# A change to a kernel

A Trainium2 kernel in raw Bass. Each change is traced through the code before it is run; then its result is given, and at the end why.

## The inputs

The reference program's inputs, by name, type and shape:

~~~text
L0_attn_x: float32 [16, 512, 128]
L0_attn_Wq: float32 [128, 128]
L0_attn_bq: float32 [128]
L0_attn_Wk: float32 [128, 128]
L0_attn_bk: float32 [128]
L0_attn_Wv: float32 [128, 128]
L0_attn_bv: float32 [128]
L0_attn_Wo: float32 [128, 128]
L0_attn_bo: float32 [128]
L0_ffn_gate_w: float32 [8, 128]
L0_ffn_w1: float32 [8, 512, 128]
L0_ffn_w2: float32 [8, 128, 512]
L0_ffn_w3: float32 [8, 512, 128]
~~~

## The kernel

This version passes the check below. Parts that the changes do not touch are left out, as marked.

~~~python
from contextlib import ExitStack
import numpy as np
import concourse.bass as bass
from concourse import mybir
P = 128
NB, L, D = 16, 512, 128
NH = 16
DK = D // NH
NT = NB * L
QC = L // P
HG = 4
NG = NH // HG
# ... lines 13 to 18 left out
E, F = 8, 512
# ... lines 20 to 31 left out
EPS = 1e-5
# ... lines 33 to 35 left out
def layer(nc, xT, x, wqT, wkT, wvT, woT, bq, bk, bv, bo, gateT, w1T, w3T, w2T, out):
    f32, bf16, i32 = mybir.dt.float32, mybir.dt.bfloat16, mybir.dt.int32
    ALU, ACT, AXX = mybir.AluOpType, mybir.ActivationFunctionType, mybir.AxisListType.X
# ... lines 39 to 46 left out
    with ctx:
        def sb(name, shape, dt=f32):
            return ctx.enter_context(nc.sbuf_tensor(name + "_sb", shape, dt))
        def sem(name):
            return ctx.enter_context(nc.semaphore(name))
# ... lines 52 to 75 left out
        VE = [sb(f"values{n}", [P, QC, NH, VW]) for n in range(2)]
        notkey0 = sb("notkey0", [P, 1])
        warm = sb("warm", [P, 1])
        rowmax = [sb(f"rowmax{n}", [P, HG * QC]) for n in range(2)]
        negmax = [sb(f"negmax{n}", [HG * QC, P]) for n in range(2)]
        negmax_parts = [sb(f"negmax_parts{n}", [HG * QC, MR, P], bf16) for n in range(2)]
        TN = sb("TN", [P, NG, L // VW, VW])
        recips = sb("recips", [P, 3, NG * QC * HG])
        T1, T2 = (sb(n, [P, NG, L // VW, DK]) for n in ("T1", "T2"))
        attn = sb("attn", [P, L // VW, NG, DK])
        attnT = sb("attnT", [D, L])
# ... lines 87 to 93 stand in the diff
        eoff = sb("eoff", [P, E])
        top = sb("top", [P, 2, QC])
        mags = sb("magnitudes", [P, QC, E])
        rank = sb("rank", [P, QC])
        H = sb("H", [P, 2, QC, E])
        Hs = sb("Hs", [P, QC, E])
        place = sb("place", [P, QC, E])
        dist = sb("dist", [P, 2, QC, E])
        absl = sb("absl", [P, QC, E])
        factor = sb("factor", [P, 2, QC, E])
        kept = sb("kept", [P, 2, QC, E])
        expd = sb("expd", [P, 2, QC, E])
        wsum = sb("wsum", [P, 2, QC])
        prefix = sb("prefix", [P, 2, QC, E])
        offs = sb("offs", [P, QC + 1, E])
        pos = [sb(f"pos{n}", [P, 2, QC], i32) for n in range(2)]
        dest = sb("dest", [P, 2, QC])
        XE = [sb(f"sent{n}", [P, QC, 2, ROW]) for n in range(2)]
        padrow = sb("padrow", [P, ROW])
        partition = sb("partition", [P, 1])
        tile_no = sb("tile_no", [1, TILES])
        table_words = maxima_sb[1][0:1, :, :].rearrange("p n q -> p (n q)").bitcast(f32)
        table_at = [0]
        def table(words):
            first = table_at[0]
            table_at[0] += words
            return table_words[:, first:table_at[0]]
        expert, row0, woff, tile_step = (table(TILES) for n in range(4))
# ... lines 122 to 171 left out
        s_pre, s_logits, s_mags = sem("gate_sum_step"), sem("logits_done"), sem("magnitudes_done")
# ... lines 173 to 177 left out
        s_cleared = sem("values_and_rows_cleared")
        s_parts_stored, STORES = [sem(f"{n}_parts_stored") for n in "qk"], (16, 16 * 3)
        s_qk_loaded, UNIT_LOADS = [sem(f"qk_loaded{n}") for n in range(2 * NG)], 16 * 2
        s_maxima_in, MAXIMA_LOADS = [sem(f"maxima_operands_loaded{n}") for n in range(MB)], 16 * 2 * 2
        s_v_step = sem("values_without_key0")
        s_mx_ready, s_mx_done = sem("mx_ready"), sem("mx_done")
        s_m_split, s_m_split_step = sem("m_split"), sem("m_split_step")
        s_m_loaded = [sem(f"m_loaded{n}") for n in range(2)]
        s_ring_ready, s_ring_done = sem("ring_ready"), sem("ring_done")
        s_pv_ready, s_acc_drained = sem("pv_ready"), sem("acc_drained")
        s_norm, s_at = sem("norm_step"), sem("attn_transposed")
# ... lines 189 to 194 stand in the diff
        s_w13, s_w2 = sem("expert_weights_in"), sem("expert_weights_out")
        s_xg = [sem(f"xg_loaded{n}") for n in range(RING)]
        s_xb_in = [sem(f"row_blocks_loaded{n}") for n in range(BRING)]
        s_turned = sem("rows_turned")
        s_up, s_lin, s_silu, s_h = sem("up_ready"), sem("lin_ready"), sem("silu_done"), sem("h_done")
        s_w_copied = sem("tile_weights_copied")
        s_y_ready, s_y = sem("y_ready"), sem("y_drained")
        s_y_out = [sem(f"y_scattered{n}") for n in range(YRING)]
        s_f_in = [sem(f"final_loaded{n}") for n in range(FRING)]
        s_f_step, s_f_rstd, s_f_sum = sem("final_step"), sem("final_rstd"), sem("final_sum")
        s_f_norm = sem("final_norm")
        s_f_stored = [sem(f"final_stored{n}") for n in range(RRING)]
        s_f_vareps = sem("final_vareps")
        UNITS, STEPS = NB * NG, 2 * QC
        PERIODS = range(-2, NB * NG)
        def is_unit(u):
            return 0 <= u < UNITS
        def is_seq(b):
            return 0 <= b < NB
        BEHIND = {(0, 3): ("k1", 2), (1, 3): ("v0", 1), (1, 5): ("v1", 1), (1, 7): ("px", -2),
                  (2, 5): ("wo0", -1), (2, 7): ("wo1", -1), (3, 3): ("q0", 3), (3, 5): ("q1", 3), (3, 7): ("k0", 3)}
# ... lines 216 to 223 stand in the diff
            ring_count += 1
        for p in PERIODS:
            for k in range(STEPS):
                if is_unit(p):
                    ring_at["st", p, 2 * k] = ring_count
                    ring_at["st", p, 2 * k + 1] = ring_count + 1
                    ring_count += 2
                if k == 1 and is_unit(p + 1):
                    ring_at["mT", p + 1] = ring_count
                    ring_count += 1
                if (p, k) in ONCE:
                    ring_at[ONCE[p, k]] = ring_count
                    ring_count += 1
                if p > -2 and (p % NG, k) in BEHIND:
                    name, off = BEHIND[p % NG, k]
                    if is_seq(p // NG + off):
# ... lines 240 to 261 left out
        def score_queries(b, g):
            return q_parts_d[b % 2, :, :, HG * g * L:HG * (g + 1) * L].rearrange("t d q -> (t d) q")\
                .unsqueeze(1).to_broadcast([PARTS * DK, PARTS, HG * L])
# ... lines 265 to 280 left out
            return (s_first_split, 8 - which) if b == 0 else (s_split, split_no(b, which) + 1)
        def halves(t):
            return HALVES if t < FULL else 1
        def rows_in(t):
            return s_xg[t % RING], 16 * (t // RING + 1)
        def blocks_in(t):
            return s_xb_in[t % BRING], 16 * (P // VW) * (t // BRING + 1)
        def blocks(t):
            return XB[t % BRING][:, 0:P * halves(t)]
        def rows_out(t):
            return s_y_out[t % YRING], 16 * sum(halves(n) for n in range(t % YRING, t + 1, YRING))
# ... lines 292 to 298 stand in the diff
            def load_xT(b):
                if is_seq(b - 2):
                    sp.wait_ge(s_ring_ready, ring_at["v1", b - 2] + 1)
                sp.dma_start(xT_sb[b % 2][:, :], xT[:, b * L:(b + 1) * L]).then_inc(s_xT[b % 2], 16)
            load_xT(0)
            sp.dma_start(wk_sb[:, :], wkT).then_inc(s_weights_qk, 16)
            load_xT(1)
            for dst, src in ((wvg_sb[:, 0:D], wvT), (gate_sb[:, :], gateT)):
                sp.dma_start(dst, src).then_inc(s_weights, 16)
            for j in range(HG):
                sp.dma_start(wo_sb[VW * j:VW * (j + 1), :],
                             woT.rearrange("(g j d) n -> j g d n", j=HG, d=DK)[j]).then_inc(s_weights, 16)
            sp.dma_start(bv_sb[:, :], bv.to_broadcast([P, D])).then_inc(s_weights, 16)
            sp.dma_start(bo_sb[:, :], bo.to_broadcast([P, D])).then_inc(s_weights, 16)
            def by_head(planes):
                return planes.rearrange("t d (h q) -> (d h) t q", q=L)
            def load_x(b):
                if is_seq(b - 1):
                    sp.wait_ge(s_ysum, b)
                sp.dma_start(x_sb[:, :, :], x_b[b]).then_inc(s_x, 16)
            def store_parts(b, which):
                sp.wait_ge(*split_done(b, which))
                if is_seq(b - 2):
# ... lines 322 to 387 left out
            for p in PERIODS[1:]:
# ... lines 389 to 391 left out
                if g == 1 and is_seq(b - 1):
                    load_x(b - 1)
                if g == 1 and is_seq(b + 2):
# ... lines 395 to 403 left out
                if UNITS - 2 * NG < p <= UNITS - NG:
                    load_weights(p - 1, s_w13, (W1, w1T), (W3, w3T))
                elif p > UNITS - NG:
# ... lines 407 to 414 left out
            sp.wait_ge(s_pv_ready, UNITS - NG)
            sp.wait_ge(s_mx_ready, QC * UNITS)
# ... lines 417 to 433 left out
            for t in range(TILES + 2):
                if t == 2:
                    load_weights(UNITS - 1, s_w2, (W2, w2T))
# ... lines 437 to 449 left out
            sp.wait_ge(s_pv_ready, UNITS)
# ... lines 451 to 468 left out
        def _(pe):
# ... lines 470 to 511 left out
            def behind(name, b):
# ... lines 513 to 532 left out
                elif name in ("v0", "v1"):
                    for i in range(QC // 2):
                        c = QC // 2 * int(name[1:]) + i
                        last = nc.tensor.matmul(bank[:, (D + E) * i:(D + E) * (i + 1)], xT_sb[b % 2][:, P * c:P * (c + 1)],
                                                wvg_sb[:, :], start=True, stop=True)
                elif name in ("wo0", "wo1"):
                    pe.wait_ge(s_at, b + 1)
                    if b == 0:
                        pe.wait_ge(s_ring_done, ring_at["gw", 0] + 1)
                    for i in range(QC // 2):
                        c = QC // 2 * int(name[2:]) + i
# ... lines 544 to 550 stand in the diff
                last.then_inc(s_ring_ready, 1)
            pe.wait_ge(s_pool_const, 1)
            spare = ones[:, :].bitcast(bf16)
            for n in range(WARMING[0]):
                nc.tensor.matmul(acc_ps[:, 0, 0:2 * P], spare[:, 0:P], spare[:, :], start=True, stop=True)
            for what in BEFORE:
                behind(*what)
            for n in range(WARMING[1]):
                nc.tensor.matmul(acc_ps[:, 0, 0:2 * P], spare[:, 0:P], spare[:, :], start=True, stop=True)
            for p in PERIODS:
                b, g = divmod(p, NG)
                for k in range(STEPS):
# ... lines 563 to 582 left out
                    if p > -2 and (g, k) in BEHIND:
                        name, off = BEHIND[g, k]
                        if is_seq(b + off):
# ... lines 586 to 625 left out
            def beside(t, place):
                if t == 0:
                    for c in (0, 1) if place == 0 else (2, 3):
                        values(UNITS - 1, c)
                if (t, place) in TAIL_RING:
                    behind(*TAIL_RING[t, place])
            pe.wait_ge(s_mx_done, QC * UNITS)
# ... lines 633 to 653 left out
        def _(act):
# ... lines 655 to 673 left out
            def behind(name, b):
# ... lines 675 to 678 left out
                if name in ("q0", "q1", "k0", "k1"):
# ... lines 680 to 682 left out
                    done = nc.scalar.activation(full[which][:, half(name)], bank[:, 0:L // 2], ACT.Identity,
                                                bias=(bq_sb, bk_sb)[which][:, 0:1])
                elif name == "gc":
                    nc.scalar.activation(wvg_sb[:, D:D + E], bank[:, 0:E], ACT.Copy)
                    done = nc.scalar.activation(ysum[:, 0:2, :], bank[:, P:3 * P].rearrange("p (n d) -> p n d", n=2), ACT.Copy)
                elif name == "gw":
                    nc.scalar.activation(wog_sb[:, D:D + E], bank[:, 0:E], ACT.Copy)
                    done = nc.scalar.activation(bog_sb[:, :], bank[:, E:2 * E], ACT.Copy)
                elif name in ("v0", "v1"):
                    chunks = slice(QC // 2 * int(name[1:]), QC // 2 * (int(name[1:]) + 1))
# ... lines 693 to 699 left out
                    nc.scalar.activation(xgate[b % 3][:, chunks, :], rows[:, :, D:D + E], ACT.Copy)
                    done = nc.scalar.activation(VE[b % 2][:, chunks, :, DK:2 * DK],
                                                rows[:, :, 0:D].rearrange("p c (h d) -> p c h d", h=NH), ACT.Copy)
                elif name in ("wo0", "wo1"):
                    chunks = slice(QC // 2 * int(name[2:]), QC // 2 * (int(name[2:]) + 1))
# ... lines 705 to 707 left out
                    done = nc.scalar.activation(attn_out[:, chunks, :], bank[:, 0:QC // 2 * (D + E)]
                                                .rearrange("p (c d) -> p c d", c=QC // 2), ACT.Copy)
                elif name == "px":
                    done = nc.scalar.activation(prefix[:, :, :, :], bank[:, 0:2 * QC * E]
                                                .rearrange("p (s c e) -> p s c e", s=2, c=QC), ACT.Copy)
                done.then_inc(s_ring_done, 1)
            def magnitudes(b):
                act.wait_ge(s_logits, b + 1)
                if b > 0:
                    act.wait_ge(s_rt, RT * b)
                nc.scalar.activation(mags[:, :, :], LL[:, 0, :, :], ACT.Abs).then_inc(s_mags, 1)
            def routing_exp(b):
                act.wait_ge(s_rt, RT * b + 8)
# ... lines 721 to 727 stand in the diff
                if t >= 2:
                    act.wait_ge(s_lin, 2 * (t - 1))
                if t == FIRST:
                    act.wait_ge(s_tab_done, 3)
                expert = act.value_load(woff_i[0:1, t:t + 1], min_val=0, max_val=(E - 1) * F)
                for to, held in ((W1T, W1), (W3T, W3)):
                    nc.scalar.activation(to[t % 2], held[:, bass.ds(expert, F)], ACT.Copy, scale=2.0)\
                      .then_inc(s_w_copied, 1)
            for what in BEFORE:
                behind(*what)
            act.wait_ge(*first_stored(0))
            for r in range(2):
                nc.scalar.dma_start(maxima_rows(QM, 0, r), maxima_queries(0)).then_inc(maxima_in(0)[0], 16)
            for p in PERIODS:
                b, g = divmod(p, NG)
                for k in range(STEPS):
# ... lines 744 to 750 left out
                    if p > -2 and (g, k) in BEHIND:
                        name, off = BEHIND[g, k]
                        if is_seq(b + off):
                            behind(name, b + off)
                    if g == 0 and k % 2 == 1 and is_seq(b - 2):
                        normed_rows(b - 2, k // 2)
                    if (g, k) == (0, 2) and is_seq(b - 2):
                        magnitudes(b - 2)
                    if (g, k) == (0, 6) and is_seq(b - 2):
                        routing_exp(b - 2)
                    if (p, k) == (UNITS - 1, 5):
# ... lines 762 to 765 left out
            for t in range(TILES):
# ... lines 767 to 772 left out
                if t == 0:
                    act.wait_ge(s_pv_ready, UNITS - 1)
# ... lines 775 to 783 left out
                for place in range(2):
                    if (t, place) in TAIL_RING:
                        behind(*TAIL_RING[t, place])
# ... lines 787 to 796 left out
        def _(dve):
# ... lines 798 to 800 left out
            def lead(which):
# ... lines 802 to 805 left out
                V.tensor_tensor(exact[:, :], exact[:, :], parts[:, 0, :], ALU.subtract).then_inc(s_first_split, 1)
                dve.wait_ge(s_first_split, n + 2)
                V.tensor_copy(parts[:, 1, :], exact[:, :]).then_inc(s_first_split, 1)
            def rest(which):
                exact, parts = full[which], qk_parts[which]
                dve.wait_ge(s_first_split, 6 + (which == 0))
                V.tensor_tensor(parts[:, 2, :], exact[:, :], parts[:, 1, :], ALU.subtract).then_inc(s_first_split, 1)
# ... lines 813 to 817 left out
            def maxima(u, c):
# ... lines 819 to 822 left out
                V.tensor_reduce(rowmax[u % 2][:, :].rearrange("p (j c) -> p j c", c=QC)[:, :, c], mx_ps[:, :, :], axis=AXX,
                                op=ALU.max, negate=True).then_inc(s_mx_done, 1)
            def sums_by_query(u):
                b, g = divmod(u, NG)
                if g == 0 and b > 0:
                    dve.wait_ge(s_norm, NORM * (b - 1) + 7)
# ... lines 829 to 831 left out
            def second_sums(b):
                dve.wait_ge(s_acc_drained, NG * (b + 1))
                dve.wait_ge(s_norm, NORM * b)
                V.scalar_tensor_tensor(out=recips[:, 1, :], in0=SUMS[:, :, 2 * DK], scalar=1e-9, in1=SUMS[:, :, 2 * DK + 1],
                                       op0=ALU.mult, op1=ALU.max).then_inc(s_norm, 1)
            def reciprocals(b):
                dve.wait_ge(s_norm, NORM * b + 2)
                V.reciprocal(recips[:, 0, :], recips[:, 0, :]).then_inc(s_norm, 1)
            def attn_to_rows(b):
                dve.wait_ge(s_norm, NORM * (b + 1))
                if b > 0:
                    dve.wait_ge(s_ring_ready, ring_at["wo1", b - 1] + 1)
# ... lines 844 to 857 stand in the diff
                return x.unsqueeze(2).to_broadcast([P, QC, E])
            def per_choice(x):
                return x.unsqueeze(1).to_broadcast([P, 2, QC, E])
            def route(rb, step):
                par = rb % 2
                def rt(n):
                    dve.wait_ge(s_rt, RT * rb + n)
                if step in (0, 6):
                    if step == 0:
                        dve.wait_ge(s_logits, rb + 1)
                    rt(step)
                    s = step // 6
                    done = V.tensor_reduce(top[:, s, :], LL[:, s, :, :], axis=AXX, op=ALU.max)
                elif step in (1, 7):
                    rt(step)
                    s = step // 6
                    done = V.scalar_tensor_tensor(out=dist[:, s, :, :], in0=LL[:, s, :, :], scalar=-1.0,
                                                  in1=per_chunk(top[:, s, :]), op0=ALU.mult, op1=ALU.add)
                elif step in (2, 8):
                    rt(step)
                    done = V.scalar_tensor_tensor(out=absl[:, :, :], in0=dist[:, step // 6, :, :], scalar=0.0,
                                                  in1=rev[:, :, :], op0=ALU.is_equal, op1=ALU.mult)
                elif step in (3, 9):
                    rt(step)
                    done = V.tensor_reduce(rank[:, :], absl[:, :, :], axis=AXX, op=ALU.max)
                elif step in (4, 10):
                    rt(step)
                    done = V.tensor_tensor(H1 if step == 4 else H2, absl[:, :, :], per_chunk(rank[:, :]), ALU.is_equal)
                elif step == 5:
# ... lines 887 to 922 stand in the diff
            def tb(ins):
                step_of_tab[0] += 1
                ins.then_inc(s_tab, 1)
                dve.wait_ge(s_tab, step_of_tab[0])
            def whole_tiles(n, rows):
                tb(V.tensor_copy(tabi[:, :], n))
                tb(V.tensor_scalar(tabi[:, :], tabi[:, :], rows.bit_length() - 1, None, ALU.logical_shift_right))
                tb(V.tensor_copy(tiles, tabi[:, :]))
            def running_sum():
                of, into = padded[:, 0, :], padded[:, 1, :]
                tb(V.tensor_copy(of[:, E:2 * E], tiles))
                for shift in (1, 2):
                    tb(V.tensor_tensor(into[:, E:2 * E], of[:, E:2 * E], of[:, E - shift:2 * E - shift], ALU.add))
                    of, into = into, of
                tb(V.tensor_tensor(cum, of[:, E:2 * E], of[:, E - 4:2 * E - 4], ALU.add))
            def tile_places(first, last):
                ge, gn = tile_by_expert(first, last)
                which = slice(first, last)
                def by_tile(x):
                    return x.unsqueeze(1).to_broadcast([1, last - first, E])
                tb(V.tensor_scalar(move, tiles, -1.0, None, ALU.mult))
                tb(V.tensor_tensor(move, move, start, ALU.subtract))
                tb(V.tensor_tensor(move[:, 0:E - 1], move[:, 0:E - 1], start[:, 1:E], ALU.add))
                tb(V.tensor_tensor(ge, tile_no[:, 0:last - first].unsqueeze(2).to_broadcast([1, last - first, E]),
                                   by_tile(cum), ALU.is_ge))
                tb(V.tensor_reduce(expert[:, which], ge, axis=AXX, op=ALU.add))
            def tile_steps(first, last):
                ge, gn = tile_by_expert(first, last)
                no = tile_step[:, 0:last - first]
                tb(V.tensor_tensor(gn, ge, move.unsqueeze(1).to_broadcast([1, last - first, E]), ALU.mult))
                tb(V.tensor_reduce(no, gn, axis=AXX, op=ALU.add))
            def tile_rows(first, last, rows):
                which = slice(first, last)
                no = tile_step[:, 0:last - first]
                tb(V.tensor_tensor(no, tile_no[:, 0:last - first], no, ALU.add))
                tb(V.tensor_tensor(no, no, start[:, 0:1].to_broadcast([1, last - first]), ALU.add))
                tb(V.tensor_scalar(row0[:, which], expert[:, which], float(REGION), None, ALU.mult))
                tb(V.scalar_tensor_tensor(out=row0[:, which], in0=no, scalar=float(rows), in1=row0[:, which],
                                          op0=ALU.mult, op1=ALU.add))
                tb(V.tensor_copy(row0_i[:, which], row0[:, which]))
                tb(V.tensor_scalar(woff[:, which], expert[:, which], float(E - 1), float(F), ALU.min, ALU.mult))
                V.tensor_copy(woff_i[:, which], woff[:, which]).then_inc(s_tab_done, 1)
            def take(n):
                tb(V.tensor_scalar(upto, cum, float(n), None, ALU.min))
                tb(V.tensor_tensor(upto[:, 1:E], upto[:, 1:E], cum[:, 0:E - 1], ALU.subtract))
                tb(V.tensor_scalar(upto, upto, 0.0, None, ALU.max))
                tb(V.tensor_tensor(taken, taken, upto, ALU.add))
            def first_tables():
                dve.wait_ge(*stored(NB - 1, 0))
                dve.wait_ge(s_offs, OFFS * ROUTED + 1)
# ... lines 973 to 975 left out
                tb(V.tensor_tensor(cnt, offs[0:1, 0, :], eoff[0:1, :], ALU.subtract))
                whole_tiles(cnt, TK)
                running_sum()
                tile_places(0, FIRST)
            def full_by_expert():
                tb(V.tensor_tensor(cnt, offs[0:1, QC, :], eoff[0:1, :], ALU.subtract))
                whole_tiles(cnt, TK)
                tb(V.tensor_tensor(tiles, tiles, taken, ALU.subtract))
                tb(V.tensor_copy(start, taken))
                running_sum()
            def rest_by_expert():
                tb(V.tensor_scalar_add(cnt, cnt, float(P - 1)))
                whole_tiles(cnt, P)
# ... lines 989 to 995 stand in the diff
                    if k == 0 and is_unit(p - 2):
                        sums_by_query(p - 2)
                    if k % 2 == 0 and is_unit(p + 2):
                        maxima(p + 2, k // 2)
                    if is_seq(b - 1):
                        if (g, k) == (1, 0):
                            second_sums(b - 1)
                        elif (g, k) == (1, 2):
                            reciprocals(b - 1)
                        elif (g, k) == (2, 2):
# ... lines 1006 to 1014 stand in the diff
                    if is_seq(b - 2) and (g, k) in ROUTE and (p, k) not in LAST_ROUTES:
                        for step in ROUTE[g, k]:
                            route(b - 2, step)
                    if (g, k) == (3, 0) and is_seq(b - 1):
                        ln_stats(b - 1, range(0, 2))
                    if (p, k) == (UNITS - 2, 2):
                        first_tables()
                    if (p, k) == (UNITS - 1, 6):
                        for at in LAST_ROUTES:
                            for step in ROUTE[at[0] % NG, at[1]]:
                                route(NB - 3, step)
                        take(FIRST)
            def tail(t):
                if t == 0:
                    for step in range(0, 9):
                        route(NB - 2, step)
                    sums_by_query(UNITS - 2)
# ... lines 1032 to 1055 stand in the diff
                elif t == 22:
                    full_by_expert()
                elif t == 24:
                    tile_places(FIRST, FULL)
                    tile_steps(FIRST, FULL)
                elif t == 26:
                    tile_rows(FIRST, FULL, TK)
                elif t == 28:
                    take(FULL - FIRST)
                elif t == 30:
                    rest_by_expert()
# ... lines 1067 to 1079 left out
            for t in range(TILES + 1):
# ... lines 1081 to 1086 left out
                if is_tile(t - 1):
# ... lines 1088 to 1091 left out
                    for w in range(halves(t - 1)):
                        at = TK * ((t - 1) % 2) + D * w
                        row = XG[(t - 1) % RING][:, w, :]
                        last = V.scalar_tensor_tensor(out=YO[(t - 1) % YRING][:, w, :], in0=y_ps[:, at:at + D],
                                                      scalar=row[:, D + 1:D + 2], in1=row[:, 0:D],
                                                      op0=ALU.mult, op1=ALU.add)
                    last.then_inc(s_y, 1)
                if is_tile(t):
                    dve.wait_ge(s_silu, t + 1)
                    n = P * halves(t)
                    for s in range(2):
                        part = slice(FC // 2 * s, FC // 2 * (s + 1))
                        dve.wait_ge(s_lin, 2 * t + s + 1)
                        V.tensor_tensor(HH[t % 2][:, part, 0:n], lin_ps[:, part, 0:n], SG[t % 2][:, part, 0:n], ALU.mult)\
                         .then_inc(s_h, 1)
            for b in range(NB):
# ... lines 1108 to 1115 left out
                for c in range(QC):
                    dve.wait_ge(s_f_step, 2 * QC * b + c + 1)
                    V.bn_aggr(f_meanvar[:, n, c, :], f_stats[:, n, c, :]).then_inc(s_f_step, 1)
                dve.wait_ge(s_f_step, 2 * QC * (b + 1))
                V.tensor_scalar(f_vareps[:, n, :], f_meanvar[:, n, :, 1], EPS, None, ALU.add)\
                 .then_inc(s_f_vareps, 1)
        @block.gpsimd
        def _(pool):
# ... lines 1124 to 1134 left out
            cst(G.tensor_scalar(centre[:, :], ident[:, :], -1.0 / D, 2.0, ALU.add, ALU.mult))
# ... lines 1136 to 1140 left out
            cst(G.tensor_scalar(eoff[:, :], eoff[:, :], 64.0, None, ALU.mult))
# ... lines 1142 to 1151 left out
            def split_negmax(u):
# ... lines 1153 to 1157 left out
                G.tensor_tensor(negmax_parts[u % 2][:, 1, :], negmax[u % 2][:, :], negmax_parts[u % 2][:, 0, :],
                                ALU.subtract).then_inc(s_m_split, 1)
            def split_lead(b, which):
# ... lines 1161 to 1168 left out
                G.tensor_tensor(exact[:, :], exact[:, :], parts[:, 0, :], ALU.subtract).then_inc(s_split_step, 1)
            def split_rest(b, which):
# ... lines 1171 to 1175 left out
                G.tensor_tensor(parts[:, 2, :], exact[:, :], parts[:, 1, :], ALU.subtract).then_inc(s_split, 1)
            def values_with_bias(b):
# ... lines 1178 to 1181 left out
                G.tensor_tensor(VEb[:, :, :, 0:DK], VEb[:, :, :, DK:2 * DK],
                                bv_sb[:, :].rearrange("p (h d) -> p h d", h=NH).unsqueeze(1)
                                           .to_broadcast([P, QC, NH, DK]), ALU.add).then_inc(s_v_step, 1)
            def values_without_key0(b):
                VEb = VE[b % 2]
                pool.wait_ge(s_v_step, 3 * b + 1)
                G.tensor_scalar(VEb[:, 0, :, DK:2 * DK], VEb[:, 0, :, 0:DK], notkey0[:, 0:1], None,
                                ALU.mult).then_inc(s_v_step, 1)
# ... lines 1190 to 1195 left out
            def per_head(n):
                return recips[:, n, :].unsqueeze(2).to_broadcast([P, NG * L // VW, DK])
            def product_of_sums(b):
                pool.wait_ge(s_norm, NORM * b + 1)
                G.tensor_tensor(product, second, z, ALU.mult).then_inc(s_norm, 1)
            def normalise_second(b):
                pool.wait_ge(s_norm, NORM * b + 3)
                G.tensor_tensor(inverse2, product, z, ALU.mult).then_inc(s_norm, 1)
                pool.wait_ge(s_norm, NORM * b + 4)
                G.tensor_tensor(product, product, second, ALU.mult).then_inc(s_norm, 1)
                G.tensor_tensor(by_head(T2), SUMS[:, :, DK:2 * DK], per_head(2), ALU.mult).then_inc(s_norm, 1)
            def normalise_first(b):
                pool.wait_ge(s_norm, NORM * b + 6)
                G.tensor_tensor(by_head(T1), SUMS[:, :, 0:DK], per_head(0), ALU.mult).then_inc(s_norm, 1)
            def normalised_sum(b):
                pool.wait_ge(s_norm, NORM * b + 7)
                if b > 0:
                    pool.wait_ge(s_at, b)
                G.tensor_tensor(attn[:, :, :, :].rearrange("p c g d -> p g c d"), T1[:, :, :, :], T2[:, :, :, :],
                                ALU.add).then_inc(s_norm, 1)
            def add_bo(b):
# ... lines 1217 to 1219 left out
                G.tensor_tensor(x_sb[:, :, :], x_sb[:, :, :],
                                bo_sb[:, :].unsqueeze(1).to_broadcast([P, QC, D]), ALU.add).then_inc(s_xb, 1)
            def residual(b):
                pool.wait_ge(s_ring_done, ring_at["wo1", b] + 1)
                if b > 0:
                    pool.wait_ge(s_logits, b)
                G.tensor_tensor(pregate[:, :, :], attn_out[:, :, D:D + E], xgate[b % 3][:, :, :], ALU.add)\
                 .then_inc(s_pre, 1)
                pool.wait_ge(s_xb, b + 1)
                if b > 0:
                    pool.wait_ge(s_sent_step, SENT_STEPS * b)
                G.tensor_tensor(ysum[:, :, :], attn_out[:, :, 0:D], x_sb[:, :, :], ALU.add).then_inc(s_ysum, 1)
            def inverse_deviation(b):
                pool.wait_ge(s_ln, LN * (b + 1))
                if b > 0:
# ... lines 1235 to 1256 stand in the diff
                G.tensor_copy(second, first).then_inc(s_sent_step, 1)
                G.tensor_copy(XE[b % 2][:, :, :, D].bitcast(i32).rearrange("p c s -> p s c"), dest[:, :, :])\
                 .then_inc(s_sent_step, 1)
                pool.wait_ge(s_sent_step, SENT_STEPS * b + QC + 2)
# ... lines 1261 to 1268 stand in the diff
                    pool.wait_ge(s_offs, OFFS * b)
                G.tensor_copy(offs[:, 0, :], offs[:, QC, :] if b > 0 else eoff[:, :]).then_inc(s_offs, 1)
# ... lines 1271 to 1276 stand in the diff
                for c in chunks:
                    G.indirect_dma_start(rows_d, bass.IndirectOffsetOnAxis(ap=pos[b % 2][:, s, c:c + 1], axis=0),
                                         XE[b % 2][:, c, s, :], None).then_inc(s_scattered, 16)
            def store_spare_rows():
                r = E * REGION
                G.dma_start(rows_d[r:r + E * TK, :].rearrange("(e p) w -> p e w", p=P),
                            padrow[:, :].unsqueeze(1).to_broadcast([P, E * HALVES, ROW])).then_inc(s_scattered, 16)
            def clear(n):
                cst(G.memset(VE[n][:, :, :, :], 0.0))
                cst(G.memset(VE[n][:, :, :, 2 * DK:2 * DK + 2], 1.0))
                cst(G.tensor_scalar(VE[n][:, 0, :, 2 * DK + 1], VE[n][:, 0, :, 2 * DK + 1], notkey0[:, 0:1],
                                    None, ALU.mult))
                G.memset(XE[n][:, :, :, :], 0.0).then_inc(s_cleared, 1)
            def beside_reduction(p, w):
                if is_unit(p + 2):
                    pool.wait_ge(s_mx_ready, QC * (p + 2) + w + 1)
            def chunk(n):
                return n // QC, range(n % QC, n % QC + 1)
            def scatter_chunk(b, n):
                if is_seq(b):
# ... lines 1297 to 1304 left out
            beside_reduction(-1, 1)
# ... lines 1306 to 1308 left out
            for p in PERIODS[2:]:
# ... lines 1310 to 1312 left out
                if g == 0:
                    beside_reduction(p, 0)
                    if is_seq(b + 2):
                        split_lead(b + 2, 0)
                    beside_reduction(p, 1)
# ... lines 1318 to 1320 left out
                    beside_reduction(p, 2)
                    if is_seq(b + 2):
                        split_rest(b + 2, 0)
                    beside_reduction(p, 3)
                    if is_seq(b + 2):
                        split_lead(b + 2, 1)
                    scatter_chunk(b - 3, 1)
                elif g == 1:
                    beside_reduction(p, 0)
                    if is_seq(b - 2):
                        finish_sent(b - 2)
                    scatter_chunk(b - 3, 2)
                    beside_reduction(p, 1)
                    if is_unit(p + 1):
                        split_negmax(p + 1)
                    if is_seq(b - 1):
# ... lines 1337 to 1345 stand in the diff
                elif g == 2:
                    beside_reduction(p, 0)
                    if is_seq(b - 1):
                        normalised_sum(b - 1)
                    scatter_chunk(b - 3, 5)
                    beside_reduction(p, 1)
                    if is_unit(p + 1):
                        split_negmax(p + 1)
                    if is_seq(b - 2):
                        count_rows(b - 2)
                    beside_reduction(p, 2)
                    if is_seq(b + 2):
                        split_rest(b + 2, 1)
                    scatter_chunk(b - 3, 6)
                    beside_reduction(p, 3)
                    if is_seq(b - 1):
                        add_bo(b - 1)
                    scatter_chunk(b - 3, 7)
                else:
                    beside_reduction(p, 0)
                    if is_seq(b - 1):
                        residual(b - 1)
                    beside_reduction(p, 1)
                    if is_unit(p + 1):
                        split_negmax(p + 1)
                    if is_seq(b + 1):
                        values_with_bias(b + 1)
# ... lines 1373 to 1379 stand in the diff
                        for s in range(2):
# ... lines 1381 to 1386 stand in the diff
                    product_of_sums(b)
                    normalise_second(b)
                    normalise_first(b)
                    normalised_sum(b)
                elif t == 2:
                    count_rows(b - 1)
                elif t == 4:
                    finish_sent(b - 1)
                elif t == 5:
                    residual(b)
                elif t == 7:
# ... lines 1398 to 1406 left out
            for t in range(TILES):
                tail(t)
                pool.wait_ge(s_y, t + 1)
                for w in range(halves(t)):
                    G.indirect_dma_start(y_d, bass.IndirectOffsetOnAxis(
                        ap=XG[t % RING][:, w, D:D + 1].bitcast(i32), axis=0), YO[t % YRING][:, w, :], None,
                        bounds_check=2 * NT - 1, oob_is_err=False).then_inc(s_y_out[t % YRING], 16)
            for b in range(NB):
# ... lines 1415 to 1418 left out
                G.tensor_scalar(f_negmean[:, n, :], f_meanvar[:, n, :, 0], -1.0, None, ALU.mult).then_inc(s_f_rstd, 1)
# ... lines 1420 to 1422 left out
                G.tensor_tensor(f_shift[:, n, :], f_negmean[:, n, :], f_rstd[:, n, :], ALU.mult).then_inc(s_f_rstd, 1)
# ... lines 1424 to 1453 left out
~~~

## The check

Each version is built for the chip and then run in the instruction-level simulator with its race detector on. The run must end, and the outputs must be finite and agree with the reference within bounds. A version can fail by a data race, a semaphore race, a deadlock, NaN or inf, wrong values, a read of memory that it has not written, or a refusal by the build. The simulator fills memory that was never written with NaN and refuses most reads of bytes that still belong to an earlier tile.

## Change 1, to the kernel above

~~~diff
--- before.py
+++ after.py
@@ -87,7 +87,7 @@
         attn_out = sb("attn_out", [P, QC, D + E])
         ysum = sb("ysum", [P, QC, D])
         stats = sb("stats", [P, QC, 6])
-        meanvar = sb("meanvar", [P, QC, 2])
+        twice_mean, twice_var, apart, apart2 = (sb(n, [P, QC]) for n in ("twice_mean", "twice_var", "apart", "apart2"))
         minushalf, rstd, shift = (sb(n, [P, QC]) for n in ("minushalf", "rstd", "shift"))
         LL = sb("logits", [P, 2, QC, E])
         rev = sb("rev", [P, QC, E])
@@ -189,6 +189,8 @@
         s_xb, s_ysum = sem("x_plus_bo"), sem("residual_sum")
         s_ln, s_rstd = sem("ln_step"), sem("rstd_done")
         s_rt, s_expd, s_offs = sem("route_step"), sem("expd_done"), sem("offsets_step")
+        s_chosen, s_larger = sem("chosen_halves_added"), sem("larger_magnitudes")
+        s_place, s_places = sem("place_added"), sem("places_by_choice")
         s_sent_step, s_scattered = sem("sent_x"), sem("scattered")
         s_tab, s_tab_done = sem("table_step"), sem("table_done")
         s_ends, s_pad = sem("expert_ends"), sem("padding_stored")
@@ -216,8 +218,8 @@
         BEFORE = (("q0", 0), ("q1", 0), ("k0", 0), ("k1", 0))
         ONCE = {(-2, 1): ("gc", 0), (-2, 2): ("gw", 0), (-2, 3): ("v0", 0), (-2, 4): ("v1", 0), (-2, 5): ("q0", 1),
                 (-2, 6): ("q1", 1), (-2, 7): ("k0", 1), (-1, 0): ("k1", 1)}
-        ROUTE = {(0, 0): range(0, 3), (0, 2): range(3, 6), (0, 4): range(6, 9), (1, 0): range(9, 10), (1, 4): range(10, 13),
-                 (2, 0): range(13, 16), (2, 4): range(16, 19), (3, 0): range(19, 20)}
+        ROUTE = {(0, 0): range(0, 3), (0, 2): range(3, 6), (0, 4): range(6, 9), (1, 0): range(9, 10), (1, 4): range(10, 12),
+                 (2, 0): range(12, 14), (2, 4): range(14, 16)}
         ring_at, ring_count = {}, 0
         for what in BEFORE:
             ring_at[what] = ring_count
@@ -292,7 +294,7 @@
         def is_tile(t):
             return 0 <= t < TILES
         SPARE, SENT = 16, 16 * 2 * QC
-        NORM, LN, RT, SENT_STEPS, OFFS = 8, 2 * QC, 20, QC + 3, QC + 1
+        NORM, LN, RSTD, RT, SENT_STEPS, OFFS = 8, QC, 9, 16, QC + 3, QC + 1
         block = ctx.enter_context(nc.Block())
         @block.sync
         def _(sp):
@@ -544,7 +546,7 @@
                         last = nc.tensor.matmul(bank[:, (D + E) * i:(D + E) * (i + 1)], attnT[:, P * c:P * (c + 1)],
                                                 wog_sb[:, :], start=True, stop=True)
                 elif name == "px":
-                    pe.wait_ge(s_rt, RT * b + 12)
+                    pe.wait_ge(s_chosen, b + 1)
                     nc.tensor.matmul(bank[:, 0:QC * E], upper[:, :], Hs[:, :, :], start=True, stop=True)
                     last = nc.tensor.matmul(bank[:, QC * E:2 * QC * E], ones[:, :], Hs[:, :, :],
                                             start=True, stop=True)
@@ -721,7 +723,7 @@
                 nc.scalar.activation(expd[:, :, :, :], dist[:, :, :, :], ACT.Exp, scale=-1.0).then_inc(s_expd, 1)
             def normed_rows(b, c):
                 if c == 0:
-                    act.wait_ge(s_rstd, 4 * (b + 1))
+                    act.wait_ge(s_rstd, RSTD * (b + 1))
                 nc.scalar.activation(XE[b % 2][:, c, 0, 0:D], ysum[:, c, :], ACT.Identity, scale=rstd[:, c:c + 1],
                                      bias=shift[:, c:c + 1]).then_inc(s_sent_step, 1)
             def copy_weights(t):
@@ -844,14 +846,10 @@
                 V.transpose(attnT[:, :], attn[:, :, :, :].rearrange("p c g d -> p (c g d)")).then_inc(s_at, 1)
             def ln_stats(b, chunks):
                 dve.wait_ge(s_ysum, b + 1)
+                if b > 0:
+                    dve.wait_ge(s_rstd, RSTD * (b - 1) + 3)
                 for c in chunks:
                     V.bn_stats(stats[:, c, :], ysum[:, c, :]).then_inc(s_ln, 1)
-            def ln_moments(b, chunks):
-                if b > 0:
-                    dve.wait_ge(s_rstd, 4 * b)
-                for c in chunks:
-                    dve.wait_ge(s_ln, LN * b + c + QC)
-                    V.bn_aggr(meanvar[:, c, :], stats[:, c, :]).then_inc(s_ln, 1)
             H1, H2 = H[:, 0, :, :], H[:, 1, :, :]
             L1, L2 = LL[:, 0, :, :], LL[:, 1, :, :]
             def per_chunk(x):
@@ -887,36 +885,23 @@
                     rt(step)
                     done = V.scalar_tensor_tensor(out=L2, in0=H1, scalar=-BIG, in1=L1, op0=ALU.mult, op1=ALU.add)
                 elif step == 11:
-                    rt(step)
-                    done = V.tensor_tensor(Hs[:, :, :], H1, H2, ALU.add)
-                elif step == 12:
-                    dve.wait_ge(s_mags, rb + 1)
-                    done = V.tensor_tensor(factor[:, :, :, :], per_choice(mags[:, :, :]),
-                                           top[:, :, :].unsqueeze(3).to_broadcast([P, 2, QC, E]), ALU.max)
-                elif step == 13:
-                    rt(step)
+                    dve.wait_ge(s_larger, rb + 1)
                     done = V.scalar_tensor_tensor(out=kept[:, :, :, :], in0=factor[:, :, :, :], scalar=JITTER2,
                                                   in1=dist[:, :, :, :], op0=ALU.mult, op1=ALU.is_ge)
-                elif step == 14:
+                elif step == 12:
                     rt(step)
                     dve.wait_ge(s_expd, rb + 1)
                     done = V.tensor_tensor(factor[:, :, :, :], kept[:, :, :, :], expd[:, :, :, :], ALU.mult)
-                elif step == 15:
+                elif step == 13:
                     rt(step)
                     done = V.tensor_reduce(wsum[:, :, :], factor[:, :, :, :], axis=AXX, op=ALU.add)
-                elif step == 16:
+                elif step == 14:
                     rt(step)
                     if is_seq(rb - 2):
                         dve.wait_ge(s_scattered, SPARE + SENT * (rb - 1))
                     done = V.reciprocal(XE[par][:, :, :, D + 1].rearrange("p c s -> p s c"), wsum[:, :, :])
-                elif step == 17:
-                    dve.wait_ge(s_offs, OFFS * (rb + 1))
-                    done = V.tensor_tensor(place[:, :, :], prefix[:, 0, :, :], offs[:, 0:QC, :], ALU.add)
-                elif step == 18:
-                    rt(step)
-                    done = V.tensor_tensor(factor[:, :, :, :], H[:, :, :, :], per_choice(place[:, :, :]), ALU.mult)
-                elif step == 19:
-                    rt(step)
+                elif step == 15:
+                    dve.wait_ge(s_places, rb + 1)
                     done = V.tensor_reduce(pos[par][:, :, :], factor[:, :, :, :], axis=AXX, op=ALU.max)
                 done.then_inc(s_rt, 1)
             step_of_tab = [0]
@@ -989,7 +974,7 @@
                 tb(V.tensor_scalar(start, taken, float(HALVES), None, ALU.mult))
                 tb(V.tensor_tensor(tiles, tiles, start, ALU.subtract))
                 running_sum()
-            LAST_ROUTES = ((UNITS - 2, 4), (UNITS - 1, 0))
+            LAST_ROUTES = ((UNITS - 2, 4),)
             for p in PERIODS:
                 b, g = divmod(p, NG)
                 for k in range(STEPS):
@@ -1006,9 +991,6 @@
                             attn_to_rows(b - 1)
                         elif (g, k) == (3, 2):
                             ln_stats(b - 1, range(2, 4))
-                            ln_moments(b - 1, range(0, 1))
-                        elif (g, k) == (3, 4):
-                            ln_moments(b - 1, range(1, 4))
                     if (p, k) == (UNITS - 1, 0):
                         tile_steps(0, FIRST)
                         tile_rows(0, FIRST, TK)
@@ -1032,24 +1014,22 @@
                 elif t == 1:
                     sums_by_query(UNITS - 1)
                     second_sums(NB - 1)
-                    for step in range(9, 14):
+                    for step in range(9, 12):
                         route(NB - 2, step)
                 elif t == 2:
                     reciprocals(NB - 1)
-                    for step in range(14, 17):
+                    for step in range(12, 15):
                         route(NB - 2, step)
                 elif t == 4:
-                    for step in range(17, 20):
-                        route(NB - 2, step)
+                    route(NB - 2, 15)
                     attn_to_rows(NB - 1)
                 elif t == 7:
                     ln_stats(NB - 1, range(QC))
-                    ln_moments(NB - 1, range(QC))
                 elif t in (12, 13):
-                    for step in range(0, 8) if t == 12 else range(8, 14):
+                    for step in range(0, 8) if t == 12 else range(8, 12):
                         route(NB - 1, step)
                 elif t in (15, 19):
-                    for step in range(14, 17) if t == 15 else range(17, 20):
+                    for step in range(12, 15) if t == 15 else range(15, 16):
                         route(NB - 1, step)
                 elif t == 20:
                     V.tensor_copy(end_i[:, :], offs[0:1, QC, :]).then_inc(s_ends, 1)
@@ -1235,22 +1215,30 @@
                     pool.wait_ge(s_sent_step, SENT_STEPS * (b - 1) + QC)
                 if b >= 2:
                     pool.wait_ge(s_scattered, SPARE + SENT * (b - 1))
-                G.tensor_scalar(rstd[:, :], meanvar[:, :, 1], EPS, 4.0, ALU.add, ALU.mult).then_inc(s_rstd, 1)
-                pool.wait_ge(s_rstd, 4 * b + 1)
+                n = RSTD * b
+                G.tensor_tensor(twice_mean[:, :], stats[:, :, 1], stats[:, :, 4], ALU.add).then_inc(s_rstd, 1)
+                G.tensor_tensor(twice_var[:, :], stats[:, :, 2], stats[:, :, 5], ALU.add).then_inc(s_rstd, 1)
+                G.tensor_tensor(apart[:, :], stats[:, :, 1], stats[:, :, 4], ALU.subtract).then_inc(s_rstd, 1)
+                pool.wait_ge(s_rstd, n + 3)
+                G.tensor_scalar(twice_var[:, :], twice_var[:, :], 4.0 / D, 4.0 * EPS, ALU.mult, ALU.add).then_inc(s_rstd, 1)
+                G.tensor_tensor(apart2[:, :], apart[:, :], apart[:, :], ALU.mult).then_inc(s_rstd, 1)
+                pool.wait_ge(s_rstd, n + 5)
+                G.tensor_tensor(rstd[:, :], twice_var[:, :], apart2[:, :], ALU.add).then_inc(s_rstd, 1)
+                pool.wait_ge(s_rstd, n + 6)
                 pool.wait_ge(s_pre, 2 * b + 1)
                 G.tensor_tensor(pregate[:, :, :], pregate[:, :, :],
                                 bog_sb[:, :].unsqueeze(1).to_broadcast([P, QC, E]), ALU.add).then_inc(s_pre, 1)
                 G.tensor_tensor(rstd[:, :], rstd[:, :], minushalf[:, :], ALU.pow).then_inc(s_rstd, 1)
-                pool.wait_ge(s_rstd, 4 * b + 2)
+                pool.wait_ge(s_rstd, n + 7)
                 pool.wait_ge(s_pre, 2 * b + 2)
                 if b > 0:
                     pool.wait_ge(s_rt, RT * b)
                     pool.wait_ge(s_mags, b)
                 G.tensor_tensor(LL[:, 0, :, :], pregate[:, :, :],
                                 rstd[:, :].unsqueeze(2).to_broadcast([P, QC, E]), ALU.mult).then_inc(s_logits, 1)
-                G.tensor_tensor(shift[:, :], meanvar[:, :, 0], rstd[:, :], ALU.mult).then_inc(s_rstd, 1)
-                pool.wait_ge(s_rstd, 4 * b + 3)
-                G.tensor_scalar(shift[:, :], shift[:, :], -1.0, None, ALU.mult).then_inc(s_rstd, 1)
+                G.tensor_tensor(shift[:, :], twice_mean[:, :], rstd[:, :], ALU.mult).then_inc(s_rstd, 1)
+                pool.wait_ge(s_rstd, n + 8)
+                G.tensor_scalar(shift[:, :], shift[:, :], -0.5, None, ALU.mult).then_inc(s_rstd, 1)
             def finish_sent(b):
                 first, second = XE[b % 2][:, :, 0, 0:D], XE[b % 2][:, :, 1, 0:D]
                 pool.wait_ge(s_sent_step, SENT_STEPS * b + QC)
@@ -1261,8 +1249,6 @@
                 G.tensor_scalar(dest[:, :, :], dest[:, :, :], float(L), None, ALU.add).then_inc(s_sent_step, 1)
             def count_rows(b):
                 pool.wait_ge(s_ring_done, ring_at["px", b] + 1)
-                if b > 0:
-                    pool.wait_ge(s_rt, RT * (b - 1) + 18)
                 if b == ROUTED + 1:
                     pool.wait_ge(s_tab_done, 1)
                 if b > 0:
@@ -1271,6 +1257,20 @@
                 for c in range(QC):
                     pool.wait_ge(s_offs, OFFS * b + 1 + c)
                     G.tensor_tensor(offs[:, c + 1, :], offs[:, c, :], prefix[:, 1, c, :], ALU.add).then_inc(s_offs, 1)
+                pool.wait_ge(s_offs, OFFS * (b + 1))
+                G.tensor_tensor(place[:, :, :], prefix[:, 0, :, :], offs[:, 0:QC, :], ALU.add).then_inc(s_place, 1)
+                pool.wait_ge(s_place, b + 1)
+                pool.wait_ge(s_rt, RT * b + 14)
+                G.tensor_tensor(factor[:, :, :, :], H[:, :, :, :], place[:, :, :].unsqueeze(1).to_broadcast([P, 2, QC, E]),
+                                ALU.mult).then_inc(s_places, 1)
+            def larger_magnitudes(b):
+                pool.wait_ge(s_mags, b + 1)
+                pool.wait_ge(s_rt, RT * b + 7)
+                G.tensor_tensor(factor[:, :, :, :], mags[:, :, :].unsqueeze(1).to_broadcast([P, 2, QC, E]),
+                                top[:, :, :].unsqueeze(3).to_broadcast([P, 2, QC, E]), ALU.max).then_inc(s_larger, 1)
+            def chosen(b):
+                pool.wait_ge(s_rt, RT * b + 11)
+                G.tensor_tensor(Hs[:, :, :], H[:, 0, :, :], H[:, 1, :, :], ALU.add).then_inc(s_chosen, 1)
             def scatter(b, s, chunks=range(QC)):
                 pool.wait_ge(s_rt, RT * (b + 1))
                 pool.wait_ge(s_sent_step, SENT_STEPS * (b + 1))
@@ -1337,9 +1337,13 @@
                         product_of_sums(b - 1)
                     scatter_chunk(b - 3, 3)
                     beside_reduction(p, 2)
+                    if is_seq(b - 2):
+                        larger_magnitudes(b - 2)
                     if is_seq(b - 1):
                         normalise_second(b - 1)
                     beside_reduction(p, 3)
+                    if is_seq(b - 2):
+                        chosen(b - 2)
                     if is_seq(b - 1):
                         normalise_first(b - 1)
                     scatter_chunk(b - 3, 4)
@@ -1373,7 +1377,6 @@
                     beside_reduction(p, 2)
                     if is_seq(b + 1):
                         values_without_key0(b + 1)
-                    beside_reduction(p, 3)
                     if is_seq(b - 1):
                         inverse_deviation(b - 1)
                     if b == NB - 1:
@@ -1381,6 +1384,9 @@
                             scatter(b - 2, s)
             def tail(t):
                 b = NB - 1
+                if t in (0, 12):
+                    larger_magnitudes(NB - 2 if t == 0 else b)
+                    chosen(NB - 2 if t == 0 else b)
                 if t == 0:
                     add_bo(b)
                 elif t == 1:
~~~

### Trace

1. Hunks in order.
- `meanvar` is replaced by four `[P, QC]` tiles.
- Four semaphores are added.
- `ROUTE` is renumbered.
- `LN` goes 8→4, new `RSTD` is 9, `RT` goes 20→16.
- PE `px` waits on `s_chosen`.
- ACT `normed_rows` waits `RSTD * (b + 1)`.
- `ln_stats` gains an `s_rstd` wait, and `ln_moments` goes.
- Route steps 11, 12, 17 and 18 leave VectorE; the rest become 0 to 15.
- `LAST_ROUTES` and the DVE tail are renumbered.
- `inverse_deviation` works from `stats`.
- `count_rows` loses an `s_rt` wait and gains `place` and `factor`.
- `larger_magnitudes` and `chosen` are new on Pool, in g == 1 and in tails 0 and 12.
- `beside_reduction(p, 3)` goes at g == 3.

2. Space and legality. SBUF changes by 4·16 − 32 = +32 bytes per partition, plus padding at most. All new Pool operands (among them `stats`, `mags`, `top`, `H`, `prefix`, `offs`) are SBUF, so the PSUM ban on GpSimd is not touched. Four semaphores are added against the 256 that the Trainium skill overview gives for the core, of which some are reserved; the total cannot be formed because of left-out lines.

3. Counts. `s_ln` takes four `bn_stats` per sequence, matching LN = 4 and `s_ln, LN * (b + 1)`. For `s_rstd`: three opening ops give n+3, scale and square n+5, sum n+6, pow n+7, product n+8, negation n+9. RSTD = 9 holds. Route increments: 3+3+3+1+2+2+2 = 16. In the tail, NB−2 gets 0–8, 9–11, 12–14 and 15; NB−1 gets 0–7, 8–11, 12–14 and 15. Each is 16.

4. Arithmetic. Are the moments right? If slots 1/4 are half means and 2/5 are count-times-variance over 64 elements each, variance is (s2+s5)/128 + (apart/2)². Four times that plus 4·EPS is `twice_var * 4.0 / D + 4.0 * EPS + apart2`, equal to the old `(var + EPS) * 4`. The shift is −0.5·twice_mean·rstd = −mean·rstd, as before. The slot meaning is not stated by the skill; the factor 4.0/D is consistent with that layout.

5. Pool hazards inside `inverse_deviation`. The GPSIMD page says consecutive Pool instructions are no barrier between cores. Every dependent op here has its wait: n+3 before `twice_var` in place and `apart2`, n+5 before the sum, n+6 before pow, n+7 before `LL` and the product, n+8 before negation. Across sequences, `residual(b)` waits `s_logits, b`, covering the old `LL` read of `rstd`; 9b+3 includes the old negation before `shift` is rewritten. ACT's old reads are covered by `SENT_STEPS * (b - 1) + QC`.

6. `stats` overwritten early? `ln_stats(b)` waits `RSTD * (b - 1) + 3`; for b = 1 that is 3, met exactly by the three readers. For b = 15 it is 129, from `inverse_deviation(14)` in the last main period. The op after the three waits for the same value, so no later increment substitutes.

7. `factor` passes between engines. For b = 0: Pool waits `s_mags` 1 and `s_rt` 7 (step 6 wrote the second `top`), then writes. Step 11 waits `s_larger` 1. Step 12 has `rt(12)`, step 13 `rt(13)`. `places` waits `s_rt` 14, so step 13's read is finished. Step 15 waits `s_places` 1. For b = 1, `larger_magnitudes` waits 23, beyond 16, so step 15's read ended. Closed both ways.

8. Step 11 without `rt(11)`: does it read stale `dist`? Step 7 wrote it; step 10's `rt(10)` came earlier on the same queue. Could `chosen` at 16b+11 be met by step 11 rather than step 10? VectorE is a strict FIFO by the PSUM page, and both increments ride on its instructions in order, so the eleventh is step 10's.

9. `Hs`, `H`, `prefix`. `chosen(b)` rewrites `Hs` after PE's `px(b-1)` read: `count_rows(b-1)` on Pool waited `s_ring_done` for it. Step 4 of b+1 rewrites H1: `places(b)` read it, and step 15 waited `s_places`; `chosen(b)` is upstream through `px` and `count_rows`. ACT writes `prefix` for b only after PE passed `s_chosen, b + 1`, whose Pool op waited 16b+11, which implies step 15 of b−1, `s_places`, and hence `s_place`. `mags` is held by `s_rt, RT * b`, downstream of `s_larger`.

10. The removed `RT * (b - 1) + 18` guarded `offs` against VectorE's place read. That read is now Pool's, and Pool itself waited `s_place, b`. `place` is rewritten after `larger_magnitudes(b)` implied `s_places, b`. VectorE's `offs` read at tail 20 follows step 15, which follows `s_offs, OFFS * (b + 1)` through Pool. Ordered.

11. Deadlock in the main loop? At g == 1 DVE k = 4 does maxima chunk 2, then step 10, then waits `s_larger`. Pool needs `s_mx_ready` for chunk 2, which DVE's own maxima already required, and step 6 from (0,4). It then needs reciprocals from (1,2). `chosen` needs step 10 and chunk 3's `s_mx_ready`; PE waits for it at (1,7). DVE takes chunk 3 at k = 6, so PE issuing it before the ring work of k = 7 is expected, but PE's lines are left out. At g == 2, `count_rows` waits for 16b+14 from (2,0), and DVE waits `s_places` only at (2,4). No cycle shows.

12. Last main trips. (UNITS−2, 0) still runs steps 12 and 13, so `count_rows(13)` finishes without steps 14 and 15. Those run at (UNITS−1, 6), before which Pool's `inverse_deviation(14)` merely waits at 224; its `stats` needs came at k = 2. `first_tables` waits on an early `s_offs` value, before the new final wait.

13. Tail. Pool t = 0 holds at `chosen(14)` until DVE t = 1 runs step 10; DVE t = 1 needs from Pool only `s_larger`, issued before it, and `s_norm` 120 from the main loop. Pool t = 0 then waits `s_y` 1, also from DVE iteration 1, so nothing is inverted. `count_rows(14)` at t = 2 waits for 238 from DVE t = 2, whose reciprocals need Pool t = 1. At t = 12 Pool waits for 247 and 251 from DVE t = 12 and 13, before `s_y` 13 of iteration 13. The place of `count_rows(15)` is left out; its new wait is met at DVE t = 15.

14. The dropped `beside_reduction(p, 3)` only paced Pool; `inverse_deviation` carries its own data waits.

15. Forecast: no fault is found. The riskiest new access is Pool's second write of `factor` while VectorE still reduces it, closed by `pool.wait_ge(s_rt, RT * b + 14)`. Remaining doubt lies in unseen PE and tail lines and the `bn_stats` layout. A pass is expected.

Verdict before the run: it passes the check (chance of passing: 84 in 100).

### Result

The version was refused by the build.

~~~text
AssertionError: tensor_tensor on nc.gpsimd: max with in0 dt.float32, in1 dt.float32 and out dt.float32 has no Pool-engine datapath: with a floating-point out the Pool engine runs only pow, or add, subtract and mult on floating-point inputs (neuron-cc: NCC_IBIR766 "the Pool engine only supports pow/add/subtract/mult for float TensorTensor", or NCC_IXCG966 / NCC_IXCG083 when in0 is a 32- or 64-bit integer); use nc.vector.tensor_tensor
  line 1457, in kernel: layer(nc, *args, out)
  line 1102, in layer: @block.gpsimd
  line 1341, in _: larger_magnitudes(b - 2)
  line 1269, in larger_magnitudes: G.tensor_tensor(factor[:, :, :, :], mags[:, :, :].unsqueeze(1).to_broadcast([P, 2, QC, E]),
~~~

## Trying a fix

The message refuses a `tensor_tensor` on `nc.gpsimd` with `ALU.max`, all three operands float32: Pool has only pow, or add, subtract and mult, for a floating-point output. The frames name `larger_magnitudes(b - 2)` at g == 1, and the tail calls the same helper. Change 1 set this off by moving VectorE's old route step 12 to Pool; trace step 2 looked only at PSUM and space. The other printed Pool operations it adds use add, subtract and mult, and the pow was there before. The repair can supply the maximum on an engine whose `tensor_tensor` has it, before step 11 reads `factor`. Inside step 11 VectorE can do so without altering `RT`, `ROUTE` or any tail range. The sum into `Hs`, `place`, the product into `factor` and the moments stay on Pool.

~~~diff
--- before.py
+++ after.py
@@ -886,4 +886,8 @@
                     done = V.scalar_tensor_tensor(out=L2, in0=H1, scalar=-BIG, in1=L1, op0=ALU.mult, op1=ALU.add)
                 elif step == 11:
+                    rt(step)
+                    dve.wait_ge(s_mags, rb + 1)
+                    V.tensor_tensor(factor[:, :, :, :], per_choice(mags[:, :, :]),
+                                    top[:, :, :].unsqueeze(3).to_broadcast([P, 2, QC, E]), ALU.max).then_inc(s_larger, 1)
                     dve.wait_ge(s_larger, rb + 1)
                     done = V.scalar_tensor_tensor(out=kept[:, :, :, :], in0=factor[:, :, :, :], scalar=JITTER2,
@@ -1264,9 +1268,4 @@
                 G.tensor_tensor(factor[:, :, :, :], H[:, :, :, :], place[:, :, :].unsqueeze(1).to_broadcast([P, 2, QC, E]),
                                 ALU.mult).then_inc(s_places, 1)
-            def larger_magnitudes(b):
-                pool.wait_ge(s_mags, b + 1)
-                pool.wait_ge(s_rt, RT * b + 7)
-                G.tensor_tensor(factor[:, :, :, :], mags[:, :, :].unsqueeze(1).to_broadcast([P, 2, QC, E]),
-                                top[:, :, :].unsqueeze(3).to_broadcast([P, 2, QC, E]), ALU.max).then_inc(s_larger, 1)
             def chosen(b):
                 pool.wait_ge(s_rt, RT * b + 11)
@@ -1338,6 +1337,4 @@
                     scatter_chunk(b - 3, 3)
                     beside_reduction(p, 2)
-                    if is_seq(b - 2):
-                        larger_magnitudes(b - 2)
                     if is_seq(b - 1):
                         normalise_second(b - 1)
@@ -1386,5 +1383,4 @@
                 b = NB - 1
                 if t in (0, 12):
-                    larger_magnitudes(NB - 2 if t == 0 else b)
                     chosen(NB - 2 if t == 0 else b)
                 if t == 0:
~~~

The refused operation is gone from Pool. On VectorE, `rt(step)` puts it after both writes of `top` and after the previous sequence's step 15 read `factor`; `s_mags` covers `mags`, and `s_larger` orders the write before `kept`. `RT` stays 16. `place` is still rewritten safely, since `chosen(b)` waits past step 15 of b−1. The build stopped before any simulation, so a race, a tail deadlock or a wrong `stats` layout could still show; the recount finds none. Chance of passing: 84 in 100.

The patched version passed the check.

The run confirms the float `max` was the one refusal in the build; the patched version was not run on a chip. The patch cures the fault. It gives up Pool's share of the maximum, and adds `rt(step)`, which waits for step 10 though `max` reads nothing from it; no run tested that wait alone. The cause's "looked only at PSUM and space" is false: step 2 also weighs "Four semaphores are added against the 256".

## Why change 1 failed

The deciding rule comes from the build's message: the operation and dtypes of a Pool `tensor_tensor` must be ones that Pool has a datapath for, wherever its operands lie. It is applied as the instruction is created, before any semaphore counts. Before the change, `V.tensor_tensor` issued this maximum, so Pool's list did not apply to it.

On a chip. The build refuses this version, so no program exists and nothing reaches a chip.

The trace in hindsight. Step 2 failed. It closed legality with "All new Pool operands ... are SBUF, so the PSUM ban on GpSimd is not touched". It tested where the operands live and never tested each operation with its dtype.

The printed code showed what to ask about: `ALU.max` in a `G.tensor_tensor`, `def sb(name, shape, dt=f32)`, and a removed VectorE step with the same operation. The other float `tensor_tensor` calls printed on Pool use add, subtract, mult or pow, so `max` was the one new kind. The limit itself is supplied by the message.

The engine table of the Trainium skill's GPSIMD Engine Reference sends elementwise add, mul and max to VectorE and gives speed as the reason. A preference for speed does not show that the build accepts the operation on Pool.

Step 7 traced the semaphores of this very instruction without asking whether it exists on Pool, and step 15 named another access as the riskiest. The counts recheck: 23, 129, 238, 247 and 251 all follow from the constants. The patched version passed with the maximum on VectorE, so Pool's waits for 23 and 247 in `larger_magnitudes` were never run. The other new Pool work ran in that version.

To carry over. When a change moves a `tensor_tensor` from VectorE to Pool, check its ALU operation and its input and output dtypes as well as its memory. For a Pool `tensor_tensor` with a floating-point output the build, as the message puts it, accepts only pow, or add, subtract and mult on floating-point inputs, so a float `max` there is refused.
